# A change to a kernel

A Trainium2 kernel in raw Bass. Each change is traced through the code before it is run; then its result is given, and at the end why.

## The inputs

From the reference program:

~~~python
kernel_name = 'mk_prb_d1_jaxref_r4_6e888b'
~~~

The reference program's inputs, by name, type and shape:

~~~text
L0_attn_x: float32 [8, 1024, 256]
L0_attn_Wq: float32 [256, 256]
L0_attn_bq: float32 [256]
L0_attn_Wk: float32 [256, 256]
L0_attn_bk: float32 [256]
L0_attn_Wv: float32 [256, 256]
L0_attn_bv: float32 [256]
L0_attn_Wo: float32 [256, 256]
L0_attn_bo: float32 [256]
L0_ffn_Wg: float32 [256, 8]
L0_ffn_W1: float32 [8, 256, 352]
L0_ffn_W2: float32 [8, 256, 352]
L0_ffn_W3: float32 [8, 352, 256]
L0_ffn_Ws1: float32 [256, 704]
L0_ffn_Ws2: float32 [256, 704]
L0_ffn_Ws3: float32 [704, 256]
~~~

## The kernel

This version passes the check below. Parts that the changes do not touch are left out, as marked.

~~~python
from contextlib import ExitStack
import numpy as np
import concourse.bass as bass
from concourse import mybir
F32 = mybir.dt.float32
F32R = mybir.dt.float32r
I32 = mybir.dt.int32
ALU = mybir.AluOpType
ACT = mybir.ActivationFunctionType
AX = mybir.AxisListType
P = 128
NB, S, D = 8, 1024, 256
N = NB * S
NH, HD = 16, 16
NE, HE = 8, 352
HC = ((0, 128), (128, 128), (256, 96))
GT = 512
NG = N // GT
NT = N // P
BT = 256
NBLK = (2 * N - NE) // BT + NE
NSLOT = NBLK * BT
NCMP = N // BT
# ... lines 24 to 31 stand in the diff
SHARED_LOADS = (3, 3, 7)
SCALE = float(HD) ** -0.5
EPS = 1e-5
FIRST = 5
PAIR_AT = (2, 6, 11, 13)
V_AT = 10
NPAD = 8
UNITS = (1, 5), (1, 3, 5, 7), (1, 2, 3, 5, 6, 7), (1, 3)
MAX_BANKS = (2, 3, 7)
# ... lines 41 to 50 left out
FIRST_WIDTHS = 352, 320, 352
WIDTHS = 224, 288, 512, 288, 320, 512, 416, 512, 352, 160, 128, 192, 192
TAIL_WIDTHS = WIDTHS[0:3] + 3 * (2 * 512,), 4 * (2 * 512,), FIRST_WIDTHS
STREAM = 8 * 512
DOUBLE = (0, 2, 5, 7, 8, 9, 10, 11, 12, 14)
KMAX, KEXP = 52, 54
NPT = 8
SCAT_AT = 26
SEMS = (
# ... lines 60 to 68 stand in the diff
    return n + 2 * hh + half if 8 * r + kc < TAIL_AT else n + 2 * half + hh
def score_bank(n):
    tail = n - 4 * TAIL_AT
    return n % 3 if tail < 0 else TAIL_BANKS[tail % 7]
class Turn:
    def __init__(self, e, sem):
        self.e, self.sem, self.seen = e, sem, {}
    def wait_ge(self, name, value):
        if value > self.seen.get(name, 0):
            self.seen[name] = value
            self.e.wait_ge(self.sem[name], value)
def value_parts():
    at = 0
    for r in range(NPAIR + 1):
        for width in (FIRST_WIDTHS * 3 if r == 0 else WIDTHS if r < NPAIR - 2 else TAIL_WIDTHS[r - NPAIR + 2]):
            yield at, at + width
            at += width
class Order:
    def run(self):
# ... lines 88 to 91 left out
        for half in range(2):
            self.norm(0, half)
# ... lines 94 to 98 left out
        self.pad(0)
        self.stats(2, 0)
        for half in range(2):
            self.norm(1, half)
# ... lines 103 to 105 left out
        for g in range(NG):
            if g + 3 < NG:
                self.stats(g + 3, 0)
            if g + 2 < NG:
                self.norm(g + 2, 0)
            if 0 < g and g + 1 < NG:
                self.columns(g + 1)
            self.pad(g + 1)
# ... lines 114 to 285 left out
    def norm(self, g, half): pass
    def columns(self, g): pass
    def split_wo(self): pass
    def pad(self, i): pass
# ... lines 290 to 295 left out
    def max_unit(self, n, bank=None): pass
# ... lines 297 to 325 left out
class Ring(Order):
# ... lines 327 to 329 left out
    def max_unit(self, n, bank=None):
# ... lines 331 to 335 left out
    def bank(self, what, i):
        return 4 + self.turns.index((what, i)) % 4
def rows(w):
    return w.rearrange("(c p) n -> p c n", p=P)
# ... lines 340 to 350 left out
def build(nc, t, out):
    ctx = ExitStack()
    with ctx:
        sem = {n: ctx.enter_context(nc.semaphore("s_" + n)) for n in SEMS}
# ... lines 355 to 358 left out
        ps = ctx.enter_context(nc.psum_tensor("ps", [P, 8, 512], F32))
# ... lines 360 to 388 left out
        m16 = sbuf(ctx, "m16", [P, 2, 2, 8])
# ... lines 390 to 392 left out
        OPS = sbuf(ctx, "OPS", [P, 12 * S], F32R)
        QO = OPS[:, 0:4 * S].rearrange("p (k n) -> p k n", k=4)
        KO = OPS[:, 4 * S:8 * S].rearrange("p (k n) -> p k n", k=4)
        VB = sbuf(ctx, "VB", [P, 8 * S])
        vb = VB[:, :].rearrange("p (b c n) -> p b c n", b=2, c=8)
        A = ExitStack()
# ... lines 399 to 402 left out
        nhalf = sbuf(A, "nhalf", [P, 4])
# ... lines 404 to 407 left out
        rstd = sbuf(A, "rstd", [P, 2, 4])
# ... lines 409 to 416 left out
        B = ExitStack()
# ... lines 418 to 426 left out
        zero = sbuf(B, "zero", [P, D])
        rt = {n: sbuf(B, "r_" + n, [P, NT, NE]) for n in ("eq", "o1", "o2", "t", "pa", "pb")}
# ... lines 429 to 438 left out
        C = ExitStack()
        OH, OL = (sbuf(C, n, [P, 2, GT], F32R) for n in ("OH", "OL"))
        sbuf(C, "sparec", [P, 2048])
        WR = [sbuf(C, f"WR{i}c", [P, RAW]) for i in range(3)]
        WB = [sbuf(C, "WB0c", [P, 2 * RAW], F32R)]
# ... lines 444 to 446 left out
        CH = OPS[:, 8192:10240].rearrange("p (b c n) -> p b c n", b=2, c=2)
        CL = OPS[:, 10240:12288].rearrange("p (b c n) -> p b c n", b=2, c=2)
        HH = OPS[:, 0:4096].rearrange("p (s n) -> p s n", s=8)
        HL = OPS[:, 4096:8192].rearrange("p (s n) -> p s n", s=8)
        orow = VB[:, 0:1024].rearrange("p (c n) -> p c n", c=2)
        sg = VB[:, 1024:2048].rearrange("p (b n) -> p b n", b=2)
        hf = VB[:, 2048:3072].rearrange("p (b n) -> p b n", b=2)
        sgq = VB[:, 1024:2048].rearrange("p (b n) -> p b n", b=4)
        hfq = VB[:, 2048:3072].rearrange("p (b n) -> p b n", b=4)
# ... lines 456 to 482 left out
        class Tensor(Order):
            def __init__(self, e):
                self.e, self.w = e, Turn(e, sem)
            def mm(self, o, l, r, start, stop):
                return self.e.matmul(o, l, r, start=start, stop=stop)
            def mm3(self, o, ks, start=True, stop=True):
                n = 3 * len(ks)
                i = 0
                for lh, ll, rh, rl in ks:
                    for l, r in ((ll, rh), (lh, rl), (lh, rh)):
                        last = self.mm(o, l, r, start and i == 0, stop and i == n - 1)
                        i += 1
                return last
            def turn(self, o, in_):
                return self.e.transpose(o, in_, ident[:, :])
            def columns(self, g):
# ... lines 499 to 503 left out
                for c in range(2):
                    for j in range(4):
                        last = self.turn(ps[:, c, j * P:(j + 1) * P], xn[:, g % 3, j, c * P:(c + 1) * P])
# ... lines 507 to 515 left out
            def project_qk(self, g, o):
# ... lines 517 to 520 left out
                bank = self.project_bank(8 * g + o)
                self.mm3(ps[:, bank, :], [(Wqk["h"][:, o // 2, c, c0:c0 + P], Wqk["l"][:, o // 2, c, c0:c0 + P],
                                           XH[:, k, c, :], XL[:, k, c, :]) for c in range(2)]).then_inc(sem["qkmm"], 1)
            def project_v(self, g, j):
                k = g % 2
                if g < NG - 1 or j == 0:
                    bank = self.project_bank(8 * g + 4 + j)
                else:
                    bank = 3
# ... lines 530 to 539 left out
            def ring_bank(self, what, i):
                at = ring.turns.index((what, i))
# ... lines 542 to 554 left out
            def max_unit(self, n, bank=None):
                r, hh, i, half = unit(n)
                k, h0 = r % 4, 64 * hh
                self.w.wait_ge(f"op{k}", 256 * (r // 4 + 1))
                if bank is None:
                    bank = self.ring_bank("max", n)
# ... lines 561 to 564 left out
            def scores(self, r, kc, hh, half):
                k, h0, n = r % 4, 64 * hh, score_index(r, kc, hh, half)
# ... lines 567 to 569 left out
                if n < 3:
                    self.w.wait_ge("xh", NG)
                    self.w.wait_ge("xl", NG)
                if n == 2:
                    self.w.wait_ge("mxred", ring.turns[0][1])
                if tail < 3:
                    self.w.wait_ge("exp", n - 2)
                elif tail < 7:
                    self.w.wait_ge("mxred", 32 * NPAIR)
                else:
                    self.w.wait_ge("exp", n - 6)
                self.mm(ps[:, score_bank(n), :], KO[h0:h0 + KEXP, k, kc * P:(kc + 1) * P],
                        QO[h0:h0 + KEXP, k, half * GT:(half + 1) * GT], True, True).then_inc(sem["smm"], 1)
            def values(self, lo, hi):
                for x in range(lo // GT, (hi + GT - 1) // GT):
                    at = slice(max(lo - GT * x, 0), min(hi - GT * x, GT))
# ... lines 586 to 588 left out
                    self.w.wait_ge("exp", 2 * n + 4)
                    self.w.wait_ge("vcp", 2 * b + 2)
                    if c == 0:
                        self.w.wait_ge("acc1", r)
                        self.w.wait_ge("vev", 4 * NG)
                    for hh in range(2):
                        for half in range(2):
                            g4 = 2 * hh + half
                            done = self.mm(ps[32 * g4:32 * g4 + 32, 3, at],
                                           vb[:, b % 2, c, 32 * (2 * j + hh):32 * (2 * j + hh) + 32],
                                           pt(n + hh)[:, half * GT:(half + 1) * GT][:, at],
                                           c == 0 and at.start == 0, c == 7 and at.stop == GT)
                    if at.stop == GT:
                        done.then_inc(sem["pv"], 1)
            def route(self, i):
# ... lines 604 to 606 left out
                self.w.wait_ge("rtm", 1)
                self.w.wait_ge("c_r", 32)
                self.w.wait_ge("ones", 1)
                b0 = self.ring_bank("count", 0)
                self.mm(ps[:, b0, :], tri[:, :], flat, True, True)
                b1 = self.ring_bank("count", 1)
                self.mm(ps[:, b1, :], onesm[:, :], flat, True, True).then_inc(sem["rtmm"], 1)
            def slot_columns(self, b):
                k = b % 2
                self.w.wait_ge(f"xs{b % 4}", 16 * (b // 4 + 1))
                if b < 2:
                    self.w.wait_ge("exp", 32 * NPAIR)
                self.w.wait_ge("sch", b - 1)
                self.w.wait_ge("scl", b - 1)
                for c in range(2):
# ... lines 622 to 632 stand in the diff
                self.w.wait_ge("sch", b + 1)
                self.w.wait_ge("scl", b + 1)
                self.w.wait_ge("wslp", b + 1)
                self.w.wait_ge("wslv", 2 * b + 1)
                if n < 4:
                    self.w.wait_ge("exp", 32 * NPAIR)
# ... lines 639 to 646 stand in the diff
                if b < 2:
                    self.w.wait_ge("mxred", 32 * NPAIR)
                self.w.wait_ge("yev", b - 1)
                for j in range(2):
                    ks = []
                    for hc in range(3):
                        n, hn, a = 3 * b + hc, HC[hc][1], W3_AT + hc * D
# ... lines 654 to 660 stand in the diff
                b = NBLK + g
                self.w.wait_ge(f"xr{b % 2}", 16 * (g // 2 + 1))
                self.w.wait_ge("sch", b)
                self.w.wait_ge("scl", b)
                self.w.wait_ge("och", g)
                self.w.wait_ge("ocl", g)
                for c in range(2):
                    for j in range(4):
                        q = self.turn(ps[:, c, j * P:(j + 1) * P], xr[:, b % 2, j, c * P:(c + 1) * P])
                q.then_inc(sem["sct"], 1)
            def shared_up(self, g, j):
                n, x = up_index(g, j), j // 2
                k, wt = (NBLK + g) % 2, WB[(NBLK + x) % 3]
                banks = 2 + 2 * (n % 2), 3 + 2 * (n % 2)
                xh, xl = CH[:, k, :, :], CL[:, k, :, :]
                at, up_at, step = ((j % 2) * P, SX + (j % 2) * P, D) if j < 4 else ((j - 4) * 4 * P, 2 * P, P)
                self.w.wait_ge("sch", NBLK + g + 1)
                self.w.wait_ge("scl", NBLK + g + 1)
                self.w.wait_ge("wslp", NBLK + x + 1)
                self.w.wait_ge("wslv", 2 * (NBLK + x) + 1)
                self.w.wait_ge("hf", NUP)
                self.w.wait_ge("sg", n - 1)
                if j == 1:
                    self.w.wait_ge("hf", n - 1)
                gate = self.mm3(ps[:, banks[0], :], self.shared_operands(xh, xl, wt, at, step))
                if j == 5:
                    gate.then_inc(sem["up"], 1)
                else:
                    gate.then_inc(sem["gmm"], 1)
# ... lines 690 to 696 stand in the diff
                self.w.wait_ge("yev", NBLK)
                self.w.wait_ge("s1", 4 * g)
                self.w.wait_ge("och", g + 1)
                self.w.wait_ge("ocl", g + 1)
                for j in range(4):
                    col = slice(j * P, (j + 1) * P)
                    self.mm3(ps[:, 6 + j // 2, (j % 2) * D:(j % 2) * D + D],
                             [(OH[:, c, col], OL[:, c, col], WoH[:, c, :], WoL[:, c, :]) for c in range(2)],
                             j % 2 == 0, False)
                for j in range(4):
                    col = slice(j * P, (j + 1) * P)
                    ks = []
                    for i in range(5):
                        n, wt = up_index(g, i), WB[(NBLK + i // 2) % 3]
# ... lines 711 to 723 stand in the diff
                self.e, self.w = e, Turn(e, sem)
            def begin(self):
                e = self.e
                e.dma_start(Wst[:, 0, :, :], rows(t["Wq"])).then_inc(sem["c_wq"], 16)
                e.dma_start(Wst[:, 1, :, :], rows(t["Wk"])).then_inc(sem["c_wk"], 16)
                e.dma_start(Wvst[:, :, 0:D], rows(t["Wv"])).then_inc(sem["c_wv"], 16)
                e.dma_start(Wvst[:, :, D:D + NE], rows(t["Wg"])).then_inc(sem["c_wv"], 16)
            def split_weights(self):
                e = self.e
                self.w.wait_ge("c_wq", 16)
                e.activation(Wqk["h"][:, 0, :, :], Wst[:, 0, :, :], ACT.Copy, scale=SCALE).then_inc(sem["wsplh"], 1)
                self.w.wait_ge("c_wk", 16)
                e.copy(Wqk["h"][:, 1, :, :], Wst[:, 1, :, :]).then_inc(sem["wsplh"], 1)
                self.w.wait_ge("c_wv", 32)
                e.copy(Wv["h"][:, :, :], Wvst[:, :, :]).then_inc(sem["wsplh"], 1)
            def split_wo(self):
                self.w.wait_ge("c_w", 64)
                self.e.copy(WoH[:, :, :], Wost).then_inc(sem["woh"], 1)
            def columns(self, g):
                self.w.wait_ge("vmm", 4 * (g - 1))
                self.w.wait_ge("xt", g + 1)
                self.e.copy(XH[:, g % 2, :, :], ps[:, 0:2, :]).then_inc(sem["xh"], 1)
            def project_qk(self, g, o):
                k, bank = g % 2, 4 + (8 * g + o) % 3
                self.w.wait_ge("bq", 1)
                self.w.wait_ge("wol", 1)
# ... lines 750 to 752 left out
                self.e.activation(qkH[:, k, o, :], ps[:, bank, :], ACT.Identity,
                                  bias=bqk[:, o:o + 1]).then_inc(sem["qkh"], 1)
            def project_v(self, g, j):
                k, bank = g % 2, 4 + (8 * g + 4 + j) % 3 if g < NG - 1 or j == 0 else 3
                self.w.wait_ge(f"vs{k}", 16 * (g // 2))
                self.w.wait_ge("lgc", g - 1)
# ... lines 759 to 761 left out
                self.e.copy(vs[:, k, j, :], ps[:, bank, 0:D + NE]).then_inc(sem["vev"], 1)
            def scores(self, r, kc, hh, half):
                m, n = 16 * r + 2 * kc + hh, score_index(r, kc, hh, half)
# ... lines 765 to 770 left out
                self.e.activation(pt(m)[:, half * GT:(half + 1) * GT], ps[:, score_bank(n), :], ACT.Exp).then_inc(sem["exp"], 1)
            def values(self, lo, hi):
                if hi % STREAM == 0:
                    r = hi // STREAM - 1
# ... lines 775 to 777 left out
                    self.e.copy(accs[:, r % 2, :], ps[:, 3, :]).then_inc(sem["acc1"], 1)
            def route(self, i):
                if i == 11:
                    self.w.wait_ge("rtd", 1)
                    self.e.activation(rs["s"][:, :], rs["s"][:, :], ACT.Exp).then_inc(sem["rte"], 1)
                elif i == 15:
                    self.w.wait_ge("rtmm", 1)
                    for j, counts in enumerate((rt["rk"], rt["pa"])):
                        self.e.copy(counts[:, :, :].rearrange("p n e -> p (n e)"), ps[:, ring.bank("count", j), :]
                                    ).then_inc(sem["rtc"], 1)
            def split_block(self, b, i):
                if b > NBLK + 2 or b == 0:
                    return
                lo, hi = pieces(b)[i]
                self.w.wait_ge(f"wb{b % 3}", loads(b))
                self.w.wait_ge("down", b - 2)
# ... lines 794 to 800 stand in the diff
                self.w.wait_ge("up", 3 * (b - 1))
                self.w.wait_ge("sct", b + 1)
                self.e.copy(CH[:, k, :, 0:BT], ps[:, k, :].rearrange("p (c n) -> p c n", c=2)).then_inc(sem["sch"], 1)
            def block_up(self, b, hc):
# ... lines 805 to 815 stand in the diff
                k, bank = b % 2, 6 + b % 2
                self.w.wait_ge(f"yr{k}", 16 * (b // 2))
                self.w.wait_ge("down", b + 1)
                self.e.copy(yr[:, k, 0:2, :].rearrange("p j d -> p (j d)"), ps[:, bank, :]).then_inc(sem["yev"], 1)
            def group_columns(self, g):
                b = NBLK + g
                self.w.wait_ge("up", NUP + 6 * (g - 1) if g > 1 else 3 * (b - 1))
                self.w.wait_ge("sct", b + 1)
                self.e.copy(CH[:, b % 2, :, :], ps[:, 0:2, :]).then_inc(sem["sch"], 1)
            def o_columns(self, g):
                self.w.wait_ge("sdn", 4 * g)
                self.w.wait_ge("oro", 32 * (g + 1))
                self.e.copy(OH[:, :, :], orow[:, :, :]).then_inc(sem["och"], 1)
            def shared_up(self, g, j):
                n = up_index(g, j)
                s, k, bank = n % 8, n % 2, 2 + 2 * (n % 2)
                self.w.wait_ge("hf", max(n - 1, NUP))
                if j < 5:
                    self.w.wait_ge("gmm", 5 * g + j + 1)
                    self.e.activation(sg[:, k, :], ps[:, bank, :], ACT.Silu).then_inc(sem["sg"], 1)
                else:
                    self.w.wait_ge("up", n + 1)
                    self.e.activation(sg[64:P, k, :], ps[0:64, bank, :], ACT.Silu).then_inc(sem["sg"], 1)
# ... lines 839 to 842 left out
                self.w.wait_ge("hf", n + 1)
                if j < 5:
                    self.e.copy(HH[:, s, :], hf[:, k, :]).then_inc(sem["hh"], 1)
                else:
                    self.e.copy(HH[64:P, s, :], hf[64:P, k, :]).then_inc(sem["hh"], 1)
        class Vector(Order):
            def __init__(self, e):
                self.e, self.w = e, Turn(e, sem)
            def stats(self, g, half):
# ... lines 852 to 855 left out
                q.then_inc(sem["st"], 1)
                if half:
                    self.w.wait_ge("st", 2 * g + 2)
                    for j in range(4):
                        q = e.bn_aggr(mv[:, k, j, :], stats[:, k, j, :])
                    q.then_inc(sem["ag"], 1)
                    self.w.wait_ge("ag", g + 1)
                    e.tensor_scalar(veps[:, k, :], mv[:, k, :, 1], EPS, None, ALU.add).then_inc(sem["ve"], 1)
# ... lines 864 to 867 left out
                                       ALU.mult, ALU.subtract).then_inc(sem["wspll"], 1)
                self.w.wait_ge("wsplh", 2)
                e.tensor_tensor(Wqk["l"][:, 1, :, :], Wst[:, 1, :, :], Wqk["h"][:, 1, :, :].bitcast(F32),
                                ALU.subtract).then_inc(sem["wspll"], 1)
                self.w.wait_ge("wsplh", 3)
                e.tensor_tensor(Wv["l"][:, :, :], Wvst[:, :, :], Wv["h"][:, :, :].bitcast(F32),
                                ALU.subtract).then_inc(sem["wspll"], 1)
# ... lines 875 to 877 left out
                e.tensor_scalar(bqk[:, 0:2], bqk[:, 0:2], SCALE, None, ALU.mult).then_inc(sem["bq"], 1)
                self.w.wait_ge("woh", 1)
                e.tensor_tensor(WoL[:, :, :], Wost, WoH[:, :, :].bitcast(F32), ALU.subtract).then_inc(sem["wol"], 1)
# ... lines 881 to 883 left out
                self.e.tensor_tensor(bor[:, :], ps[:, 3, 0:D], bor[:, :], ALU.add).then_inc(sem["ob"], 1)
            def norm(self, g, half):
# ... lines 886 to 892 left out
                q.then_inc(sem["norm"], 1)
# ... lines 894 to 898 left out
                                     ALU.subtract).then_inc(sem["xl"], 1)
            def project_qk(self, g, o):
                k, bank = g % 2, 4 + (8 * g + o) % 3
# ... lines 902 to 906 left out
                                            ).then_inc(sem["qkl"], 1)
            def max_unit(self, n, bank=None):
                u = n % 32
                r, hh, i, half = unit(n)
                bank = ring.bank("max", n) if bank is None else bank
                if u // 2 not in DOUBLE or r < 2:
                    self.w.wait_ge("mxmm", n + 1)
                    self.e.reduce_max(mx[:, r % 2, hh, i, half:half + 1], ps[:, bank, :], AX.X).then_inc(sem["mxred"], 1)
                elif half:
                    self.w.wait_ge("mxmm", n + 1)
                    self.e.reduce_max(mx[:, r % 2, hh, i, :], ps[:, bank - 1:bank + 1, :], AX.X).then_inc(sem["mxred"], 2)
# ... lines 918 to 924 left out
                self.e.tensor_reduce(m16[:, r % 2, :, :], mx[:, r % 2, :, :, :], AX.X, ALU.max).then_inc(sem["m16"], 1)
# ... lines 926 to 929 left out
                                 ).then_inc(sem["mtr"], 1)
            def route(self, i):
# ... lines 932 to 940 left out
                                    ).then_inc(sem["rt"], 1)
# ... lines 942 to 947 left out
                                    ).then_inc(sem["rt"], 1)
# ... lines 949 to 951 left out
                                           ).then_inc(sem["rt"], 1)
# ... lines 953 to 958 left out
                                    ).then_inc(sem["rt"], 1)
# ... lines 960 to 965 left out
                                    ).then_inc(sem["rt"], 1)
                elif i == 13:
                    w.wait_ge("rg", 3)
                    e.reciprocal(prob[:, 0, :], rs["r"][:, :]).then_inc(sem["rt"], 1)
                elif i == 23:
                    w.wait_ge("rg", 16)
                    e.tensor_tensor(cmpn[:, :, :],
                                    rt["pa"][:, NT - 1, :].rearrange("p (e u) -> p e u", u=1).broadcast_to([P, NE, NCMP]),
                                    crow[:, 8:8 + NCMP].rearrange("p (u j) -> p u j", u=1).broadcast_to([P, NE, NCMP]),
                                    ALU.is_gt).then_inc(sem["rt"], 1)
                elif i == 24:
                    w.wait_ge("rt", 11)
                    e.tensor_reduce(cnt["nb"][:, :], cmpn[:, :, :], AX.X, ALU.add).then_inc(sem["rt"], 1)
                elif i == 28:
                    w.wait_ge("rg", 22)
                    e.tensor_tensor(
                        cmpb[:, :, :],
                        crow[:, 8 + NCMP:8 + NCMP + NBLK].rearrange("p (b u) -> p b u", u=1).broadcast_to([P, NBLK, NE]),
                        cnt["ia"][:, :].rearrange("p (u e) -> p u e", u=1).broadcast_to([P, NBLK, NE]), ALU.is_ge
                    ).then_inc(sem["rt"], 1)
                elif i == 29:
                    w.wait_ge("rt", 13)
                    e.tensor_reduce(bex[:, :], cmpb[:, :, :], AX.X, ALU.add).then_inc(sem["rt"], 1)
                elif i == 30:
                    w.wait_ge("rt", 14)
                    e.tensor_scalar(bex[:, :], bex[:, :], float(NE - 1), float(P), ALU.min, ALU.mult
                                    ).then_inc(sem["rt"], 1)
                elif i == 31:
                    w.wait_ge("rt", 15)
                    e.tensor_scalar(widx[:, :], bex[:, :], crow[:, 8 + NCMP + NBLK:9 + NCMP + NBLK], None, ALU.add
                                    ).then_inc(sem["rtw"], 1)
                elif i == 33:
                    w.wait_ge("rg", 26)
                    e.tensor_reduce(rs["m1"][:, :], by["t"], AX.X, ALU.add).then_inc(sem["rt"], 1)
                elif i == 35:
                    w.wait_ge("rg", 27)
                    e.tensor_reduce(rs["m2"][:, :], by["t"], AX.X, ALU.add).then_inc(sem["rt"], 1)
            def split_block(self, b, i):
                if b > NBLK + 2:
                    return
                lo, hi = pieces(b)[i]
                wt = WB[b % 3]
                if b == 0:
                    self.w.wait_ge("wb0", loads(0))
                    self.e.tensor_copy(wt[:, lo:hi], WR[0][:, lo:hi]).then_inc(sem["wsh"], 1)
                if i == 0:
                    return
# ... lines 1013 to 1022 stand in the diff
                self.w.wait_ge("up", 3 * (b - 1))
                self.w.wait_ge("sch", b + 1)
                self.e.tensor_tensor(CL[:, k, :, 0:BT], ps[:, k, :].rearrange("p (c n) -> p c n", c=2),
                                     CH[:, k, :, 0:BT].bitcast(F32), ALU.subtract).then_inc(sem["scl"], 1)
            def block_up(self, b, hc):
                e = self.e
                hn, n = HC[hc][1], 3 * b + hc
# ... lines 1030 to 1038 stand in the diff
                e.tensor_tensor(HL[0:hn, s, 0:BT], hfq[0:hn, k, :], HH[0:hn, s, 0:BT].bitcast(F32),
                                ALU.subtract).then_inc(sem["hl"], 1)
            def group_columns(self, g):
                b = NBLK + g
                self.w.wait_ge("up", NUP + 6 * (g - 1) if g > 1 else 3 * (b - 1))
                self.w.wait_ge("sch", b + 1)
                self.e.tensor_tensor(CL[:, b % 2, :, :], ps[:, 0:2, :], CH[:, b % 2, :, :].bitcast(F32),
                                     ALU.subtract).then_inc(sem["scl"], 1)
            def o_columns(self, g):
                self.w.wait_ge("sdn", 4 * g)
                self.w.wait_ge("och", g + 1)
                self.e.tensor_tensor(OL[:, :, :], orow[:, :, :], OH[:, :, :].bitcast(F32),
                                     ALU.subtract).then_inc(sem["ocl"], 1)
            def shared_up(self, g, j):
# ... lines 1053 to 1055 left out
                self.w.wait_ge("hh", max(n - 1, NUP))
                self.w.wait_ge("hl", max(n - 1, NUP))
                self.w.wait_ge("up", n + 1)
                self.w.wait_ge("sg", n + 1)
                if j < 5:
                    e.tensor_tensor(hf[:, k, :], ps[:, 3 + 2 * (n % 2), :], sg[:, k, :], ALU.mult).then_inc(sem["hf"], 1)
                    self.w.wait_ge("hh", n + 1)
                    e.tensor_tensor(HL[:, s, :], hf[:, k, :], HH[:, s, :].bitcast(F32), ALU.subtract).then_inc(sem["hl"], 1)
                else:
                    e.tensor_tensor(hf[64:P, k, :], ps[64:P, 2 + 2 * (n % 2), :], sg[64:P, k, :], ALU.mult
                                    ).then_inc(sem["hf"], 1)
                    self.w.wait_ge("hh", n + 1)
                    e.tensor_tensor(HH[0:64, s, :], hf[64:P, k, :], HH[64:P, s, :].bitcast(F32), ALU.subtract
                                    ).then_inc(sem["hl"], 1)
            def shared_down(self, g):
                e, k = self.e, g % 2
                self.w.wait_ge(f"yr{k}", 16 * ((NBLK + 1 - k) // 2 + g // 2))
                self.w.wait_ge("rtp", 1)
                for j in range(4):
# ... lines 1075 to 1077 left out
                    e.scalar_tensor_tensor(yr[:, k, j, :], gath[:, j, 0, :], prob[:, 0, i:i + 1],
                                           ps[:, 6 + j // 2, (j % 2) * D:(j % 2) * D + D], ALU.mult, ALU.add
                                           ).then_inc(sem["s1"], 1)
# ... lines 1081 to 1083 left out
                if g == NG - 1:
                    self.w.wait_ge("xb", g + 1)
                    for j in range(4):
                        self.w.wait_ge("gf", 4 * g + j + 1)
                        e.tensor_tensor(yr[:, k, j, :], yr[:, k, j, :], xres[:, j, :], ALU.add).then_inc(sem["fin"], 1)
# ... lines 1089 to 1092 left out
                                            ALU.mult, ALU.add).then_inc(sem["gf"], 1)
        class Pool(Order):
# ... lines 1095 to 1097 left out
                self.e.memset(nhalf[:, :], -0.5).then_inc(sem["nhalf"], 1)
# ... lines 1099 to 1112 left out
                    self.e.tensor_tensor(rstd[:, k, :], veps[:, k, :], nhalf[:, :], ALU.pow).then_inc(sem["rstd"], 1)
            def pad(self, i):
# ... lines 1115 to 1117 left out
                self.e.memset(vb.rearrange("p b c (h d) -> p (b c) h d", d=32)[:, 2 * i:2 * i + 2, :, HD:32], 1.0
                              ).then_inc(sem["pad"], 1)
            def finish_v(self, g):
                e, k = self.e, g % 2
                self.w.wait_ge("vev", 4 * g + 4)
                e.tensor_copy(Lg[:, 4 * g:4 * g + 4, :], vs[:, k, :, D:D + NE]).then_inc(sem["lgc"], 1)
            def load_v(self, b, f):
                i = 2 * b + f
                self.w.wait_ge("vcp", i)
                self.w.wait_ge(f"vs{f}", 16 * (b + 1))
                self.e.dma_start(vst[:, :, :], v_rows[b, f]).then_inc(sem["vst"], 16)
            def spread_v(self, b, f):
                i = 2 * b + f
                self.w.wait_ge("pad", NPAD)
                self.w.wait_ge("pv", 64 * (b - 1))
                self.w.wait_ge("vst", 16 * (i + 1))
                self.e.tensor_copy(vb[:, b % 2, 4 * f:4 * f + 4, :].rearrange("p c (h d) -> p c h d", d=32)[:, :, :, 0:HD],
                                   vst[:, :, :].rearrange("p c (h d) -> p c h d", d=HD)).then_inc(sem["vcp"], 1)
            def begin_heads(self):
# ... lines 1137 to 1140 left out
                e.memset(onesm[:, :], 1.0).then_inc(sem["ones"], 1)
                e.memset(mone[:, :], -1.0).then_inc(sem["ones"], 1)
                e.memset(zero[:, :], 0.0).then_inc(sem["zmem"], 1)
            def max_unit(self, n, bank=None):
# ... lines 1145 to 1147 left out
                if u == 31:
                    self.w.wait_ge("m16", r + 1)
                    e.tensor_scalar(m16[:, k2, :, :], m16[:, k2, :, :], -1.0, None, ALU.mult).then_inc(sem["mng"], 1)
                    self.w.wait_ge("mtr", r - 1)
                    self.w.wait_ge("mng", r + 1)
                    e.tensor_copy(mneg[:, k2, :, 0, :].bitcast(F32R), m16[:, k2, :, :]).then_inc(sem["mnh"], 1)
                    self.w.wait_ge("mnh", r + 1)
                    e.tensor_tensor(mneg[:, k2, :, 1, :], m16[:, k2, :, :], mneg[:, k2, :, 0, :], ALU.subtract
                                    ).then_inc(sem["mnl"], 1)
            def heads(self, r, i):
                if i == 1:
                    self.w.wait_ge("ones", 2)
                    self.w.wait_ge("asd", 16 * (r + 1))
                    self.e.tensor_tensor(sq[:, :], sq[:, :], mone[:, :], ALU.pow).then_inc(sem["rcp"], 1)
                if i != 3:
                    return
                self.w.wait_ge("asb", 16 * (r + 1))
                self.e.tensor_tensor(accs[:, r % 2, :], accs[:, r % 2, :], asum[:, :], ALU.mult
                                     ).then_inc(sem["nrm"], 1)
            def pack_expert(self, x):
# ... lines 1168 to 1180 stand in the diff
                if i in (2, 8):
                    w.wait_ge("c_r", 32)
                    w.wait_ge("rt", 2 if i == 2 else 7)
                    e.tensor_tensor(by["t"], by["eq"], over_tiles(crow[:, 0:8]), ALU.mult).then_inc(sem["rg"], 1)
                if i == 8:
                    e.tensor_tensor(rs["s"][:, :], rs["m2"][:, :], rs["m1"][:, :], ALU.subtract).then_inc(sem["rtd"], 1)
                elif i == 11:
                    w.wait_ge("rt", 9)
                    e.tensor_tensor(by["eq"], by["o1"], by["o2"], ALU.add).then_inc(sem["rtm"], 1)
                elif i == 12:
                    w.wait_ge("rte", 1)
                    e.tensor_scalar(rs["r"][:, :], rs["s"][:, :], 1.0, None, ALU.add).then_inc(sem["rg"], 1)
                elif i == 14:
                    w.wait_ge("rt", 10)
                    e.tensor_tensor(prob[:, 1, :], rs["s"][:, :], prob[:, 0, :], ALU.mult).then_inc(sem["rtp"], 1)
                elif i == 16:
                    w.wait_ge("rtc", 2)
                    e.tensor_tensor(by["rk"], by["rk"], by["pa"], ALU.subtract).then_inc(sem["rg"], 1)
                elif 17 <= i < 23:
                    self.add_shifted(i - 17, NT, by["pa"], by["pb"], 4)
                elif i == 25:
                    w.wait_ge("rt", 12)
                    self.add_shifted(0, NE, cnt["nb"][:, :], cnt["ia"][:, :], 16)
                elif i == 26:
                    self.add_shifted(1, NE, cnt["ib"][:, :], cnt["ia"][:, :], 16)
                elif i == 27:
                    self.add_shifted(2, NE, cnt["ib"][:, :], cnt["ia"][:, :], 16)
                elif i == 28:
                    w.wait_ge("rg", 22)
                    e.tensor_tensor(cnt["base"][:, :], cnt["ia"][:, :], cnt["nb"][:, :], ALU.subtract
                                    ).then_inc(sem["rg"], 1)
                elif i == 29:
                    w.wait_ge("rg", 23)
                    e.tensor_scalar(cnt["first"][:, :], cnt["base"][:, :], float(BT), None, ALU.mult).then_inc(sem["rg"], 1)
                elif i == 30:
                    e.tensor_tensor(by["pb"], by["pa"], by["rk"], ALU.add).then_inc(sem["rg"], 1)
                elif i == 31:
                    w.wait_ge("rg", 25)
                    e.tensor_tensor(by["pb"], by["pb"], over_tiles(cnt["first"][:, :]), ALU.add).then_inc(sem["rtb"], 1)
                elif i == 32:
                    w.wait_ge("rtb", 1)
                    e.tensor_tensor(by["t"], by["pb"], by["o1"], ALU.mult).then_inc(sem["rg"], 1)
                elif i == 34:
                    w.wait_ge("rt", 16)
                    e.tensor_tensor(by["t"], by["pb"], by["o2"], ALU.mult).then_inc(sem["rg"], 1)
                    e.tensor_copy(slot[:, 0, :], rs["m1"][:, :]).then_inc(sem["rts"], 1)
                elif i == 36:
                    w.wait_ge("rt", 17)
                    e.tensor_copy(slot[:, 1, :], rs["m2"][:, :]).then_inc(sem["rts"], 1)
            def add_shifted(self, level, n, a, b, done):
# ... lines 1231 to 1233 left out
                self.w.wait_ge("rg", done + 2 * level)
                e.tensor_copy(b[:, 0:sh], a[:, 0:sh]).then_inc(sem["rg"], 1)
                e.tensor_tensor(b[:, sh:n], a[:, sh:n], a[:, 0:n - sh], ALU.add).then_inc(sem["rg"], 1)
            def clear_slots(self, b, n):
                self.w.wait_ge("zmem", 1)
                if n > 0:
                    self.w.wait_ge("smm", n)
                self.e.dma_start(Xs[b * BT:(b + 1) * BT, :].rearrange("(p j) d -> p j d", p=P),
                                 zero[:, :].rearrange("p (u d) -> p u d", u=1).broadcast_to([P, 2, D])
                                 ).then_inc(sem["zero"], 16)
# ... lines 1244 to 1247 left out
            def scatter_rows(self, g, i, n):
                e, k = self.e, g % 2
                self.w.wait_ge("rts", 2)
                self.w.wait_ge("zero", 16 * NBLK)
                self.w.wait_ge(f"xg{k}", 16 * (g // 2 + 1))
                self.w.wait_ge("smm", n)
                j, c = divmod(i, 2)
                e.indirect_dma_start(
                    Xs[:, :], bass.IndirectOffsetOnAxis(ap=slot[:, c, 4 * g + j:4 * g + j + 1], axis=0),
                    xr[:, k, j, :], None).then_inc(sem[f"sc{k}"], 16)
            def gather_weights(self, b):
# ... lines 1259 to 1265 stand in the diff
                                              bass.IndirectOffsetOnAxis(ap=widx[:, b:b + 1], axis=0)
                                              ).then_inc(sem[f"wb{k}"], 16)
                else:
                    self.w.wait_ge("wslp", b - 2)
                    self.w.wait_ge("wslv", 2 * (b - 2))
                    w1, w2, w3, x, done = t["Ws1"], t["Ws2"], t["Ws3"], b - NBLK, sem[f"wb{k}"]
                    parts = ((0, 2 * D, D, w1), (SX, 2 * D, D, w2)) if x < 2 else (
                        (0, 2 * P, P, w1), (2 * P, 2 * P, P, w2), (4 * P, 2 * P, 64, w1), (4 * P + 64, 2 * P, 64, w2))
                    for i, (at, size, width, w) in enumerate(parts):
                        c0 = x * D if i < 2 else 5 * P
                        lo = at if i < 2 else 4 * P
                        self.e.dma_start(WR[k][:, lo:lo + size].rearrange("p (c n) -> p c n", c=2)
                                         [:, :, at - lo:at - lo + width], rows(w[:, c0:c0 + width])).then_inc(done, 16)
                    if x < 2:
                        self.e.dma_start(WR[k][:, 2 * SX:3 * SX].rearrange("p (c n) -> p c n", c=2),
                                         rows(w3[x * D:(x + 1) * D, :])).then_inc(done, 16)
                    else:
                        self.e.dma_start(WR[k][:, 6 * P:8 * P], w3[4 * P:5 * P, :]).then_inc(done, 16)
                        for i in range(2):
                            self.e.dma_start(WR[k][64 * i:64 * i + 64, 8 * P:10 * P], w3[5 * P:5 * P + 64, :]
                                             ).then_inc(done, 16)
            def split_block(self, b, i):
                if b > NBLK + 2 or i != 0:
                    return
# ... lines 1290 to 1300 stand in the diff
                self.w.wait_ge("yr1", 16 * (NBLK // 2))
                self.w.wait_ge("rtp", 1)
                self.w.wait_ge("gf", i - 3)
                if i == 0:
                    attention_over(self.w)
                for c in range(2):
                    self.e.indirect_dma_start(gath[:, j, c, :], None, Ys[:, :],
                                              bass.IndirectOffsetOnAxis(ap=slot[:, c, i:i + 1], axis=0)
                                              ).then_inc(sem[f"ga{j}"], 16)
            def shared_down(self, g):
                e, k = self.e, g % 2
                self.w.wait_ge("ob", 1)
                self.w.wait_ge("res", 16 * (g + 1))
                self.w.wait_ge("hl", up_index(g + 1, 0))
                e.tensor_tensor(xres, xres, bor[:, :].rearrange("p (u d) -> p u d", u=1).broadcast_to([P, 4, D]),
                                ALU.add).then_inc(sem["xb"], 1)
                if g < NG - 1:
                    self.w.wait_ge("gf", 4 * g + 4)
                    self.w.wait_ge("xb", g + 1)
                    e.tensor_tensor(yr[:, k, :, :], yr[:, k, :, :], xres, ALU.add).then_inc(sem["ya"], 1)
        class Sync(Order):
            def __init__(self, e):
                self.e, self.w = e, Turn(e, sem)
            def load_x(self, g):
                self.w.wait_ge("norm", 2 * (g - 3))
                self.e.dma_start(xt[:, g % 4, :, :], x_v[g]).then_inc(sem[f"x{g % 4}"], 16)
            def begin(self):
# ... lines 1328 to 1331 left out
                e.dma_start(Wost, rows(t["Wo"])).then_inc(sem["c_w"], 16)
                e.dma_start(bqk[:, 0:2], t["bq"].rearrange("(m p) -> p m", p=P), allow_slow_non_contiguous=True
# ... lines 1334 to 1342 left out
            def norm(self, g, half):
                if half:
                    self.w.wait_ge("norm", 2 * g + 2)
# ... lines 1346 to 1492 left out
~~~

## The check

Each version is built for the chip and then run in the instruction-level simulator with its race detector on. The run must end, and the outputs must be finite and agree with the reference within bounds. A version can fail by a data race, a semaphore race, a deadlock, NaN or inf, wrong values, a read of memory that it has not written, or a refusal by the build. The simulator fills memory that was never written with NaN and refuses most reads of bytes that still belong to an earlier tile.

## Change 1, to the kernel above

~~~diff
--- before.py
+++ after.py
@@ -24,8 +24,12 @@
 NPAIR = NB * NH // 2
 NUP = 3 * NBLK
 RAW = 4 * HE + 3 * D
-W2_AT, W3_AT = 2 * HE, 4 * HE
-PIECES = ((0, W2_AT), (W2_AT, W3_AT), (W3_AT, RAW))
+W1C, W2C = HE + 32, 2 * P
+W2_AT = 2 * W1C
+W3_AT = W2_AT + 2 * W2C
+REST = W3_AT + 3 * D
+LO = REST + 4 * 64
+PIECES = ((0, W2_AT), (W2_AT, W3_AT), (W3_AT, REST))
 SX = 2 * D
 SHARED = (((0, SX), (SX, 2 * SX), (2 * SX, 3 * SX)), ((0, SX), (SX, 2 * SX), (2 * SX, 3 * SX)),
           ((0, 4 * P), (4 * P, 6 * P), (6 * P, 10 * P)))
@@ -60,9 +64,9 @@
     "c_ident c_bor c_wq c_wk c_wv c_w c_ali c_one c_pad c_r x0 x1 x2 x3 xn0 xn1 xn2 qh0 qh1 ql0 ql1 vs0 vs1 op0 op1 op2 op3 md0 md1 mx0 mx1 "
     "vst asd sdw asb ox0 ox1 zero wd xg0 xg1 sc0 sc1 wb0 wb1 wb2 xs0 xs1 xs2 xs3 yr0 yr1 xr0 xr1 oro ga0 ga1 ga2 ga3 res "
     "xt qkmm vmm mxmm smm pv obmm rtmm sct gmm up down sdn "
-    "wsplh woh xh qkh vev exp acc1 rte rtc wsh sch sg hh yev och "
-    "wspll bq wol ob st ag ve norm xl qkl mxred m16 mtr rcp rt rtw wslv scl hf hl ocl s1 gf fin "
-    "nhalf rstd lgc pad vcp ones zmem mng mnh mnl nrm rg rtd rtm rtp rtb rts wslp xb ya"
+    "ulo wsplh woh xh qkh vev exp acc1 rte rtc wsh sch sg hh yev och "
+    "us wspll bq wol ob st ag ve norm xl qkl mxred m16 mtr rcp rt rtw wslv scl hf hl ocl s1 gf fin "
+    "up2 wsr nhalf rstd lgc pad vcp ones zmem mng mnh mnl nrm rg rtd rtm rtp rtb rts wslp xb ya"
 ).split()
 def score_index(r, kc, hh, half):
     n = 32 * r + 4 * kc
@@ -622,11 +626,17 @@
                     for j in range(2):
                         q = self.turn(ps[:, k, (2 * c + j) * P:(2 * c + j + 1) * P], xslot(b)[:, j, c * P:(c + 1) * P])
                 q.then_inc(sem["sct"], 1)
-            def operands(self, xh, xl, wt, at, hn):
-                return [(wt[:, at + c * HE:at + c * HE + hn], wt[:, RAW + at + c * HE:RAW + at + c * HE + hn],
+            def operands(self, xh, xl, wt, at, step):
+                return [(wt[:, at + c * step:at + c * step + P], wt[:, LO + at + c * step:LO + at + c * step + P],
                          xh[:, c, :], xl[:, c, :]) for c in range(2)]
+            def up_rest(self, o, xh, xl, wt):
+                for c in range(2):
+                    both = wt[:, REST + c * P:REST + (c + 1) * P]
+                    self.mm(o, both, xl[:, c, :], c == 0, False)
+                    last = self.mm(o, both, xh[:, c, :], False, c == 1)
+                return last
             def block_up(self, b, hc):
-                h0, hn = HC[hc]
+                h0 = HC[hc][0]
                 n = 3 * b + hc
                 bank, wt = 2 + n % 4, WB[b % 3]
                 xh, xl = CH[:, b % 2, :, 0:BT], CL[:, b % 2, :, 0:BT]
@@ -639,8 +649,12 @@
                     self.w.wait_ge("acc1", NPAIR)
                     self.w.wait_ge("mxred", 32 * NPAIR)
                 self.w.wait_ge("hf", n - 3)
-                self.mm3(ps[0:hn, bank, 0:BT], self.operands(xh, xl, wt, h0, hn))
-                self.mm3(ps[0:hn, bank, BT:2 * BT], self.operands(xh, xl, wt, W2_AT + h0, hn)).then_inc(sem["up"], 1)
+                self.mm3(ps[:, bank, 0:BT], self.operands(xh, xl, wt, h0, W1C))
+                if hc < 2:
+                    up = self.mm3(ps[:, bank, BT:2 * BT], self.operands(xh, xl, wt, W2_AT + h0, W2C))
+                else:
+                    up = self.up_rest(ps[:, bank, BT:2 * BT], xh, xl, wt)
+                up.then_inc(sem["up"], 1)
             def block_down(self, b):
                 bank, wt = 6 + b % 2, WB[b % 3]
                 self.w.wait_ge("wslv", 2 * b + 2)
@@ -654,7 +668,7 @@
                         self.w.wait_ge("hh", n + 1)
                         self.w.wait_ge("hl", n + 1)
                         ks.append((HH[0:hn, n % 8, j * P:(j + 1) * P], HL[0:hn, n % 8, j * P:(j + 1) * P],
-                                   wt[0:hn, a:a + D], wt[0:hn, RAW + a:RAW + a + D]))
+                                   wt[0:hn, a:a + D], wt[0:hn, LO + a:LO + a + D]))
                     q = self.mm3(ps[:, bank, j * D:(j + 1) * D], ks)
                 q.then_inc(sem["down"], 1)
             def group_columns(self, g):
@@ -690,7 +704,7 @@
                     self.w.wait_ge("hf", n - 1)
                     self.mm3(ps[:, banks[1], :], self.shared_operands(xh, xl, wt, up_at, step)).then_inc(sem["up"], 1)
             def shared_operands(self, xh, xl, wt, at, step):
-                return [(wt[:, at + c * step:at + c * step + P], wt[:, RAW + at + c * step:RAW + at + c * step + P],
+                return [(wt[:, at + c * step:at + c * step + P], wt[:, LO + at + c * step:LO + at + c * step + P],
                          xh[:, c, :], xl[:, c, :]) for c in range(2)]
             def shared_down(self, g):
                 self.w.wait_ge("wslv", 2 * (NBLK + 3))
@@ -711,13 +725,13 @@
                         a = 2 * SX + (i % 2) * D if i < 4 else 6 * P
                         self.w.wait_ge("hh", n + 1)
                         self.w.wait_ge("hl", n + 1)
-                        ks.append((HH[:, n % 8, col], HL[:, n % 8, col], wt[:, a:a + D], wt[:, RAW + a:RAW + a + D]))
+                        ks.append((HH[:, n % 8, col], HL[:, n % 8, col], wt[:, a:a + D], wt[:, LO + a:LO + a + D]))
                     out_j = ps[:, 6 + j // 2, (j % 2) * D:(j % 2) * D + D]
                     self.mm3(out_j, ks, False, False)
                     n, wt, a = up_index(g, 5), WB[(NBLK + 2) % 3], 8 * P
                     self.w.wait_ge("hh", n + 1)
                     self.w.wait_ge("hl", n + 1)
-                    self.mm(out_j, HH[:, n % 8, col], wt[:, RAW + a:RAW + a + D], False, False)
+                    self.mm(out_j, HH[:, n % 8, col], wt[:, LO + a:LO + a + D], False, False)
                     self.mm(out_j, HH[:, n % 8, col], wt[:, a:a + D], False, j % 2 == 1).then_inc(sem["sdn"], 1)
         class Scalar(Order):
             def __init__(self, e):
@@ -794,7 +808,7 @@
                 if b in (1, 2):
                     self.w.wait_ge("acc1", NPAIR)
                     self.w.wait_ge("zero", 16 * NBLK)
-                    self.w.wait_ge("wd", 80 * NE)
+                    self.w.wait_ge("wd", 112 * NE)
                 self.e.copy(WB[b % 3][:, lo:hi], WR[b % 3][:, lo:hi]).then_inc(sem["wsh"], 1)
             def slot_columns(self, b):
                 k = b % 2
@@ -805,11 +819,18 @@
                 hn, n = HC[hc][1], 3 * b + hc
                 s, k, bank = n % 8, n % 4, 2 + n % 4
                 self.w.wait_ge("hf", n - 3)
+                if hc == 2:
+                    self.w.wait_ge("hl", n - 3)
+                    self.w.wait_ge("hh", n - 3)
                 self.w.wait_ge("up", n + 1)
+                if hc == 2:
+                    self.e.copy(hfq[0:64, k, :], ps[64:P, bank, BT:2 * BT]).then_inc(sem["ulo"], 1)
                 self.e.activation(sgq[0:hn, k, :], ps[0:hn, bank, 0:BT], ACT.Silu).then_inc(sem["sg"], 1)
                 if b or hc:
                     self.split_block(b + 1, hc)
                 self.w.wait_ge("down", (n - 8) // 3 + 1)
+                if hc == 2:
+                    self.w.wait_ge("up2", b + 1)
                 self.w.wait_ge("hf", n + 1)
                 self.e.copy(HH[0:hn, s, 0:BT], hfq[0:hn, k, :]).then_inc(sem["hh"], 1)
             def block_down(self, b):
@@ -1013,10 +1034,10 @@
                 self.w.wait_ge("wsh", 3 * b + i + 1)
                 if b == NBLK + 2 and i == 2:
                     hi = 8 * P
-                    self.e.tensor_tensor(wt[64:P, RAW + hi:RAW + hi + D], WR[b % 3][64:P, hi:hi + D],
+                    self.e.tensor_tensor(wt[64:P, LO + hi:LO + hi + D], WR[b % 3][64:P, hi:hi + D],
                                          wt[64:P, hi:hi + D].bitcast(F32), ALU.subtract)
-                    self.e.tensor_scalar(wt[0:64, RAW + hi:RAW + hi + D], WR[b % 3][0:64, hi:hi + D], 0.0, None, ALU.mult)
-                self.e.tensor_tensor(wt[:, RAW + lo:RAW + hi], WR[b % 3][:, lo:hi], wt[:, lo:hi].bitcast(F32),
+                    self.e.tensor_scalar(wt[0:64, LO + hi:LO + hi + D], WR[b % 3][0:64, hi:hi + D], 0.0, None, ALU.mult)
+                self.e.tensor_tensor(wt[:, LO + lo:LO + hi], WR[b % 3][:, lo:hi], wt[:, lo:hi].bitcast(F32),
                                      ALU.subtract).then_inc(sem["wslv"], 1)
             def slot_columns(self, b):
                 k = b % 2
@@ -1030,9 +1051,16 @@
                 s, k, bank = n % 8, n % 4, 2 + n % 4
                 self.w.wait_ge("hh", n - 3)
                 self.w.wait_ge("hl", n - 3)
-                self.w.wait_ge("sg", n + 1)
-                e.tensor_tensor(hfq[0:hn, k, :], ps[0:hn, bank, BT:2 * BT], sgq[0:hn, k, :], ALU.mult
-                                ).then_inc(sem["hf"], 1)
+                if hc < 2:
+                    self.w.wait_ge("sg", n + 1)
+                    e.tensor_tensor(hfq[:, k, :], ps[:, bank, BT:2 * BT], sgq[:, k, :], ALU.mult).then_inc(sem["hf"], 1)
+                else:
+                    self.w.wait_ge("ulo", b + 1)
+                    e.tensor_tensor(hfq[0:64, k, :], ps[0:64, bank, BT:2 * BT], hfq[0:64, k, :], ALU.add
+                                    ).then_inc(sem["us"], 1)
+                    self.w.wait_ge("sg", n + 1)
+                    e.tensor_tensor(hfq[64:96, k, :], ps[96:P, bank, 0:BT], sgq[64:96, k, :], ALU.mult
+                                    ).then_inc(sem["hf"], 1)
                 if b or hc:
                     self.split_block(b + 1, hc)
                 self.w.wait_ge("hh", n + 1)
@@ -1168,13 +1196,18 @@
                 e = self.e
                 w1, w2, w3 = t["W1"][x], t["W2"][x], t["W3"][x]
                 d = Wd[x * P:(x + 1) * P, :]
-                e.dma_start(d[:, 0:W2_AT].rearrange("p (c n) -> p c n", c=2), rows(w1)).then_inc(sem["wd"], 16)
-                e.dma_start(d[:, W2_AT:W3_AT].rearrange("p (c n) -> p c n", c=2), rows(w2)).then_inc(sem["wd"], 16)
+                gate = d[:, 0:W2_AT].rearrange("p (c n) -> p c n", c=2)
+                e.dma_start(gate[:, :, 0:HE], rows(w1)).then_inc(sem["wd"], 16)
+                e.dma_start(gate[:, :, HE:W1C], rows(w2[:, W2C + 64:HE])).then_inc(sem["wd"], 16)
+                e.dma_start(d[:, W2_AT:W3_AT].rearrange("p (c n) -> p c n", c=2), rows(w2[:, 0:W2C])
+                            ).then_inc(sem["wd"], 16)
+                e.dma_start(d[:, REST:RAW].rearrange("p (c n) -> p c n", c=2), rows(w2[:, W2C:W2C + 64])
+                            ).then_inc(sem["wd"], 16)
                 e.dma_start(d[:, W3_AT:W3_AT + 2 * D].rearrange("p (c n) -> p c n", c=2), rows(w3[0:2 * P, :])
                             ).then_inc(sem["wd"], 16)
-                e.dma_start(d[0:96, W3_AT + 2 * D:RAW], w3[2 * P:HE, :]).then_inc(sem["wd"], 16)
+                e.dma_start(d[0:96, W3_AT + 2 * D:REST], w3[2 * P:HE, :]).then_inc(sem["wd"], 16)
                 self.w.wait_ge("zmem", 1)
-                e.dma_start(d[96:P, W3_AT + 2 * D:RAW], zero[0:32, :]).then_inc(sem["wd"], 16)
+                e.dma_start(d[96:P, W3_AT + 2 * D:REST], zero[0:32, :]).then_inc(sem["wd"], 16)
             def route(self, i):
                 e, w = self.e, self.w
                 by = {n: rt[n][:, :, :] for n in rt}
@@ -1259,7 +1292,7 @@
                 k = b % 3
                 if b < NBLK:
                     self.w.wait_ge("rtw", 1)
-                    self.w.wait_ge("wd", 80 * NE)
+                    self.w.wait_ge("wd", 112 * NE)
                     self.w.wait_ge("wslp", b - 2)
                     self.w.wait_ge("wslv", 2 * (b - 2))
                     self.e.indirect_dma_start(WR[k][:, :], None, Wd[:, :],
@@ -1290,11 +1323,25 @@
                 lo, hi = pieces(b)[0]
                 wt = WB[b % 3]
                 self.w.wait_ge("wsh", 3 * b + 1)
-                self.e.tensor_tensor(wt[:, RAW + lo:RAW + hi], WR[b % 3][:, lo:hi], wt[:, lo:hi].bitcast(F32),
-                                     ALU.subtract).then_inc(sem["wslp"], 1)
+                if b < NBLK:
+                    rest = wt[:, REST:LO].rearrange("p (c u n) -> p c u n", c=2, u=2)
+                    raw = WR[b % 3][:, REST:RAW].rearrange("p (c n) -> p c n", c=2)
+                    self.e.tensor_copy(rest[:, :, 0, :], raw).then_inc(sem["wsr"], 1)
+                low = self.e.tensor_tensor(wt[:, LO + lo:LO + hi], WR[b % 3][:, lo:hi], wt[:, lo:hi].bitcast(F32),
+                                           ALU.subtract)
+                if b < NBLK:
+                    self.w.wait_ge("wsr", b + 1)
+                    low = self.e.tensor_tensor(rest[:, :, 1, :], raw, rest[:, :, 0, :].bitcast(F32), ALU.subtract)
+                low.then_inc(sem["wslp"], 1)
             def block_up(self, b, hc):
                 if b or hc:
                     self.split_block(b + 1, hc)
+                if hc == 2:
+                    k = (3 * b + hc) % 4
+                    self.w.wait_ge("sg", 3 * b + hc + 1)
+                    self.w.wait_ge("us", b + 1)
+                    self.e.tensor_tensor(hfq[0:64, k, :], hfq[0:64, k, :], sgq[0:64, k, :], ALU.mult
+                                         ).then_inc(sem["up2"], 1)
             def gather_rows(self, g, j):
                 i = 4 * g + j
                 self.w.wait_ge("yr0", 16 * ((NBLK + 1) // 2))
~~~

### Trace

1. The diff in order.
- Constants: `W1C`, `W2C`, `W2_AT`, `W3_AT`, `REST`, `LO`, `PIECES`.
- `SEMS`: `ulo`, `us`, `up2` and `wsr` are added.
- Tensor: `operands` takes a step; `up_rest` is new; `block_up` writes all 128 partitions; `block_down` and the shared code index low parts by `LO`.
- Scalar: `wd` becomes 112*NE; `block_up` hc==2 copies ps[64:128] to hfq[0:64] and waits `hl`, `hh`, `up2`.
- Vector: low parts at `LO`; `block_up` hc==2 becomes an add and a multiply.
- Pool: `pack_expert` issues seven DMAs; `gather_weights` waits 112*NE; `split_block` fills REST:LO; `block_up` gains a multiply on hfq[0:64].

2. Do the sizes agree? W1C=384, W2C=256, W2_AT=768, W3_AT=1280, REST=2048, LO=2304. RAW=4*352+768=2176, which is REST+128, so the packed row is full. LO+REST=4352=2*RAW, the width of `WB0c`. The shared pieces reach 1536, and LO+1536=3840 fits. The allocations of `WB[1]` and `WB[2]` are left out.

3. Is every byte of `Wd` written and counted? Columns 0:768 come from W1 (352 of each 384) and W2[:, 320:352] (32 of each). Then 768:1280 is W2[:, 0:256], 2048:2176 is W2[:, 256:320], and 1280:2048 is W3 with its zero rows. That is seven DMAs, 7*16=112, so 112*NE agrees in both waits.

4. Do the products have the right rows? For hc=2, h0=256, the gate stationary operand takes columns 256:384 of each half. Output partitions 0:96 are W1 rows 256..351 and partitions 96:128 are W2 rows 320..351. `up_rest` takes REST+c*128, laid out as 64 high and 64 low columns, so partitions 0:64 carry high times (xl+xh) and 64:128 low times (xl+xh). Adding the two halves gives up rows 256..319. With hfq[64:96] = ps[96:128] * sgq[64:96], all 96 rows match the W3 order. For hc<2, `W2_AT + h0` with step 256 is right. Each half of the bank is opened after the other group has finished, and a start clears bits, not data, per the Trainium skill (PSUM).

5. Who writes REST:LO before PE reads it? Pool copies `rest[:, :, 0, :]` with `wsr` after `wsh` ≥ 3b+1, which follows the load of WR. It waits `wsr` ≥ b+1 and writes the low half with `wslp`. PE waits `wslp` ≥ b+1. For reuse, Scalar's `wsh` for b follows `down` ≥ b-2, so block b-3 has been consumed. The gather of b waits `wslp` ≥ b-2, after raw has been read. Those bytes are ordered; for b=0 Vector's `wsh` serves after `wb0`.

6. Are hfq and sgq safe across slots? At b=1, hc=2: n=5, k=1. Scalar waits `hl` ≥ 2 and `hh` ≥ 2, so n=1's readers of slot 1 have finished before the copy. Vector waits `ulo` ≥ 2 before its in-place add; Pool waits `us` ≥ 2 and `sg` ≥ 6; Scalar waits `up2` ≥ 2 and `hf` ≥ 6 before copying HH; Vector's HL waits `hh` ≥ 6. sgq slot 1 is next written at n=9, on Scalar after its own `up2` wait. This chain is closed.

7. Can the engines wait on each other in a ring? Scalar raises `ulo` and `sg` before any new wait on Vector or Pool for the same n. It runs `split_block(b + 1, 2)` before waiting `up2`. Vector's `us` needs only `ulo`, and its `hf` needs `sg`. Pool then needs `us` and `sg`. At b=0, n=2, the waits on `hl` and `hh` are at -1 and vanish; at the last block the split serves NBLK as before. The printed lines show no cycle, though part of `Order.run` is left out.

8. Are the new operands legal? Scalar's copy starts at PSUM partition 64 and SBUF partition 0 over 64 partitions. Vector's multiply reads PSUM from partition 96 and SBUF from 64, over 32. Each Vector instruction has one PSUM and one SBUF input, so the rule on two SBUF inputs in different quadrants is not met. Pool's multiply is entirely in SBUF with both inputs at partition 0. Nothing here is refused by a rule on view.

9. What orders the two engines on the PSUM bank itself? Before, Vector waited `sg` ≥ n+1 ahead of its only read of the bank, so Scalar's Silu had finished. Now at hc==2 Scalar issues
`self.e.copy(hfq[0:64, k, :], ps[64:P, bank, BT:2 * BT])` with `ulo`, then
`self.e.activation(sgq[0:hn, k, :], ps[0:hn, bank, 0:BT], ACT.Silu)` with `sg`.
Vector waits only `ulo` ≥ b+1 and issues
`e.tensor_tensor(hfq[0:64, k, :], ps[0:64, bank, BT:2 * BT], ...)`; its wait for `sg` comes after that.
For b=0: n=2, bank 2+2%4=4. When `ulo` reaches 1, Scalar starts the Silu on ps[0:96, 4, 0:256] and Vector starts the add on ps[0:64, 4, 256:512]. One bank is 512 fp32, so both are in bank 4, and quadrants 0 and 1 are shared.

10. Does an earlier wait close it? Vector's `hh` and `hl` waits are for n-3. `ulo` follows the copy, not the Silu. Scalar's waits before the Silu are `hf`, `hl`, `hh` at n-3 and `up` at n+1, none of which comes after Vector's add. Nothing orders the two reads. The Trainium skill (PSUM) says ScalarE and VectorE on one bank × quadrant at once raise a collision, reads against reads included and at disjoint columns too. They start from the same event, so overlap is the normal schedule, and it recurs at b=1 with n=5, bank 3, and at every later block.

11. Could other new reads clash likewise? Vector's multiply on ps[96:128, bank, 0:BT] waits `sg`, after both Scalar reads. PE's next write of the bank, at n+4, waits `hf` ≥ n+1, after Vector's second read. These are ordered.

12. The layout, counts, slots and waits close. The fault left is the pair of unordered PSUM reads in step 9, met at the first block's hc=2 on the ordinary schedule. The values would be right if the check accepted two readers in one bank, and that is the doubt that remains. The forecast is a PSUM bank conflict between Scalar's Silu and Vector's add.

Verdict before the run: it fails with a data race (chance of passing: 35 in 100).

### Result

The version failed with a data race.

~~~text
PsumBankConflict: PSUM bank conflict (core 0): DVE READ(ps) and the earlier Activation READ(ps) both use PSUM bank 4, partitions 0-31, and nothing orders them: the earlier instruction is Activation instruction #2277 and engine DVE is only synchronized with Activation instructions through #2276.
Prior Instruction I-32990 : ACT Activation out=[dt.float32@VB_set+1536:[[8192, 96], [1, 256]]] in=[dt.float32@ps_set+2048:[[4096, 96], [1, 256]], 0, 1, 0] func=ActivationFunctionType.Silu  update:S[s_sg]++1
Current Instruction I-25279 : DVE TensorTensor wait:S[s_ulo]>=1 out=[dt.float32@VB_set+2560:[[8192, 64], [1, 256]]] in=[dt.float32@ps_set+2304:[[4096, 64], [1, 256]], dt.float32@VB_set+2560:[[8192, 64], [1, 256]]] op=AluOpType.add  update:S[s_us]++1
~~~

## Trying a fix

Step 9 found this fault. The message's PSUM bank 4 is its case b=0, n=2: Activation #2277 is the Silu, and the wait `s_ulo` >= 1 reaches only the copy, #2276. Vector's add must also wait for `sg` >= n+1; delaying only the add leaves the new layout intact.

~~~diff
--- before.py
+++ after.py
@@ -1057,7 +1057,7 @@
                 else:
                     self.w.wait_ge("ulo", b + 1)
+                    self.w.wait_ge("sg", n + 1)
                     e.tensor_tensor(hfq[0:64, k, :], ps[0:64, bank, BT:2 * BT], hfq[0:64, k, :], ALU.add
                                     ).then_inc(sem["us"], 1)
-                    self.w.wait_ge("sg", n + 1)
                     e.tensor_tensor(hfq[64:96, k, :], ps[96:P, bank, 0:BT], sgq[64:96, k, :], ALU.mult
                                     ).then_inc(sem["hf"], 1)
~~~

With `sg` >= n+1 ahead of the add, both of Scalar's reads of the bank finish before either of Vector's. Scalar raises `sg` without waiting for the same block's `us` or `up2`, so no ring is added, and no count or allocation changes. The remaining risk is a second fault hidden by this stop, perhaps in the left-out definitions of `WB[1]` and `WB[2]` or in the order of calls. The printed waits on `wslp`, `up2` and `hh` look closed, so passing is likely. Chance of passing: 84 in 100.

The patched version passed the check.

The run confirms that the bank conflict is gone and that no second fault stood behind it in the check; the patched version was not run on a chip. Moving the `sg` wait above the add is a cure: Scalar's Silu now completes before Vector reads the bank. It gives up only the overlap of the add with the Silu, which the rule forbids, and keeps the packed layout.

## Why change 1 failed

The deciding rule is the Trainium skill's page on PSUM: two engines on one bank and quadrant at once collide, reads against reads and disjoint columns included. Before the change, the `sg` wait ahead of Vector's one read of the bank protected these lines. On trn2 the page measures an error status and mostly wrong data for the readers, so the result on a chip would be harmed if the two overlap (not run).

The trace in hindsight. The forecast was right. Steps 9 and 10 decided it, and they hold. Step 8's "Each Vector instruction has one PSUM and one SBUF input" is false: Vector's HL subtract after the `hh` wait takes `hfq` and `HH`, both SBUF. For the two new instructions it holds. Step 4's "W1 rows 256..351" and "W2 rows 320..351" are columns of W1 and W2, as step 3 writes them for W2; its match of partitions holds. The result settles step 12's doubt whether two readers in one bank count as a fault. Step 7 rests partly on the omitted `Order.run`, and step 2 leaves `WB[1]` and `WB[2]` open; the patched version passed, which bears both out for the check.

To carry over. When a change adds a PSUM access or moves a wait, check that each pair of accesses by two engines to one bank and quadrant is ordered one way or the other, reads against reads included. A wait on the semaphore of one read does not cover a later read by the same engine.
